# A change to a kernel

A Trainium2 kernel in Tile for eight cores. Each change is traced through the code before it is run; then its result is given, and at the end why.

## The inputs

From the reference program:

~~~python
kernel_name = 'mk_metaformer_d1_conv_nchw128_r4_de9199'
_drawn_inputs = setup_float32
def setup_float32(seed: int=0):
    np.random.seed(seed)
    _w = jnp.asarray
    def _rec_inputs():
        import jax
        import jax.numpy as jnp
        _gk = jax.random.key(0)
        x = -7.109e-05 + 0.9999 * jax.random.normal(jax.random.fold_in(_gk, 1), (8, 32, 64, 64), jnp.float32)
        return x
    x = _rec_inputs()
    def _L0_conv_setup():
        import jax, jax.numpy as jnp
        import numpy as np
        HEADS = 4
        DIM_HEAD = 32
        LN_EPS = 1e-05
        key = jax.random.key(0)
        k1, k2, k3 = jax.random.split(key, 3)
        B, C, T, F = (8, 32, 64, 64)
        hidden = HEADS * DIM_HEAD
        x = jax.random.normal(k1, (B, C, T, F), dtype=jnp.float32)
        w_qkv = jax.random.normal(k2, (hidden * 3, C), dtype=jnp.float32) * (1.0 / np.sqrt(C))
        b_qkv = jnp.zeros((hidden * 3,), dtype=jnp.float32)
        w_out = jax.random.normal(k3, (C, hidden), dtype=jnp.float32) * (1.0 / np.sqrt(hidden))
        b_out = jnp.zeros((C,), dtype=jnp.float32)
        g_ln = jnp.ones((C,), dtype=jnp.float32)
        return {'x': x, 'w_qkv': w_qkv, 'b_qkv': b_qkv, 'w_out': w_out, 'b_out': b_out, 'g_ln': g_ln}
    _L0_conv_all = _L0_conv_setup()
    _L0_conv_in = {k: v for k, v in _L0_conv_all.items() if k in ('w_qkv', 'b_qkv', 'w_out', 'b_out', 'g_ln')}
    del _L0_conv_all
    def _L0_ffn_setup():
        import jax, jax.numpy as jnp
        import numpy as np
        B, N, D, C, E, K = (8, 2048, 32, 32, 8, 2)
        key = jax.random.key(0)
        k0, k1, k2 = jax.random.split(key, 3)
        x = jax.random.normal(k0, (B, N, D), dtype=jnp.float32)
        router_w = jax.random.normal(k1, (D, E), dtype=jnp.float32) * 0.05
        router_b = jnp.zeros((E,), dtype=jnp.float32)
        expert_w = jax.random.normal(k2, (E, D, C), dtype=jnp.float32) * (1.0 / np.sqrt(D))
        expert_b = jnp.zeros((E, C), dtype=jnp.float32)
        return {'x': x, 'router_w': router_w, 'router_b': router_b, 'expert_w': expert_w, 'expert_b': expert_b}
    _L0_ffn_all = _L0_ffn_setup()
    _L0_ffn_in = {k: v for k, v in _L0_ffn_all.items() if k in ('router_w', 'router_b', 'expert_w', 'expert_b')}
    del _L0_ffn_all
    return {'x': x, 'L0_conv_w_qkv': _L0_conv_in['w_qkv'], 'L0_conv_b_qkv': _L0_conv_in['b_qkv'], 'L0_conv_w_out': _L0_conv_in['w_out'], 'L0_conv_b_out': _L0_conv_in['b_out'], 'L0_conv_g_ln': _L0_conv_in['g_ln'], 'L0_ffn_router_w': _L0_ffn_in['router_w'], 'L0_ffn_router_b': _L0_ffn_in['router_b'], 'L0_ffn_expert_w': _L0_ffn_in['expert_w'], 'L0_ffn_expert_b': _L0_ffn_in['expert_b']}
def setup_float32(seed=0):
    import zlib
    import numpy as np
    out = dict(_drawn_inputs(seed))
    spreads = {'L0_conv_b_qkv': (0.0, 2.0),
     'L0_conv_b_out': (0.0, 0.1),
     'L0_conv_g_ln': (1.0, 0.2),
     'L0_ffn_router_b': (0.0, 0.1),
     'L0_ffn_expert_b': (0.0, 0.1)}
    factors = {'L0_conv_w_qkv': 8.0, 'L0_conv_w_out': 8.0}
    for name, (base, spread) in spreads.items():
        noise = np.random.default_rng([zlib.crc32(name.encode()), seed]).standard_normal(out[name].shape)
        drawn = base * np.exp(spread * noise) if base else spread * noise
        out[name] = jnp.asarray(drawn.astype(out[name].dtype))
    for name, factor in factors.items():
        out[name] = (out[name] * factor).astype(out[name].dtype)
    return out
def setup_inputs():
    return {k: jnp.asarray(v).astype(jnp.bfloat16) for k, v in setup_float32(0).items()}
~~~

## The kernel

This version passes the check below. Lines that stand in the diff are not repeated here, as marked.

~~~python
import numpy as np
import ml_dtypes
import concourse.bass as bass
from concourse import mybir
from concourse.libnrt import logical_to_physical_core_id, PhysicalAddress
from concourse.replica_groups import get_dma_mask_from_physical
F32 = mybir.dt.float32
F32R = mybir.dt.float32r
BF = mybir.dt.bfloat16
I32 = mybir.dt.int32
ACT = mybir.ActivationFunctionType
ALU = mybir.AluOpType
AX = mybir.AxisListType
ENG = mybir.EngineType
LN_EXP_SET = 6
NORM2_LIMIT = 160.0
def input_shard_spec():
    return {"x": (("core_a", "core_b", "hbm"), None, None, None)}
def kernel(tc, ins, outs):
    nc = tc.nc
    x_d = ins["x"]
    wqkv, bqkv = ins["L0_conv_w_qkv"], ins["L0_conv_b_qkv"]
    wout, bout, gln = ins["L0_conv_w_out"], ins["L0_conv_b_out"], ins["L0_conv_g_ln"]
    rw, rb = ins["L0_ffn_router_w"], ins["L0_ffn_router_b"]
    ew, eb = ins["L0_ffn_expert_w"], ins["L0_ffn_expert_b"]
    out = outs[0]
    p = np.arange(128)
    eye = np.eye(128)
    bdg = (p[:, None] // 32 == p[None, :] // 32).astype(np.float64)
    cen = eye - bdg / 32.0
    gm = (p[:, None] // 32 == np.arange(4)[None, :]).astype(np.float64)
    z = np.zeros((128, 44))
    for i in range(44):
        if i % 16 >= 12:
            z[:, i] = gm[:, i % 16 - 12]
    last = (p % 32 == 31).astype(np.float64)[:, None]
    sel = np.zeros((128, 4, 128))
    for t in range(4):
        for g in range(4):
# ... lines 40 to 52 stand in the diff
        nc.vector.memset(wz[:], 0.0)
        xv = x_d[:, :, :, :].rearrange("b c (g t) f -> (b g) c (t f)", g=4)
        x = P.tile([128, 1024], BF, name="x")
        cb = P.tile([128, NCB], BF, name="cb")
        nc.sync.dma_start(out=x[:, 0:512], in_=xv[:, :, 0:512])
        nc.scalar.dma_start(out=cb[:], in_=cb_d[:, :])
        wb3 = P.tile([128, 3, 33], BF, name="wb3")
        nc.sync.dma_start(out=x[:, 512:1024], in_=xv[:, :, 512:1024])
        nc.scalar.dma_start(out=wb3[:, :, 0:32], in_=wqkv[:, :].rearrange("(s p) c -> p s c", s=3))
        nc.sync.dma_start(out=wb3[:, :, 32:33], in_=bqkv[:].rearrange("(s p) -> p s", s=3).unsqueeze(2))
        won = P.tile([32, 128], BF, name="won")
        nc.sync.dma_start(out=won[:], in_=wout[:, :])
        sel = P.tile([128, 4, 128], BF, name="sel")
        nc.sync.dma_start(out=sel[:].rearrange("p a b -> p (a b)"), in_=se_d[:, :])
# ... lines 67 to 72 stand in the diff
        rwr = P.tile([128, 8], BF, name="rwr")
        nc.sync.dma_start(out=rwr[:], in_=rw[:, :].unsqueeze(0).to_broadcast([4, 32, 8]))
        rbt = P.tile([128, 8], BF, name="rbt")
        nc.sync.dma_start(out=rbt[:], in_=rb[:].unsqueeze(0).to_broadcast([128, 8]))
        ebr = P.tile([32, 32], BF, name="ebr")
        nc.sync.dma_start(out=ebr[:], in_=eb[:, :].unsqueeze(0).to_broadcast([4, 8, 32]))
        ewr = P.tile([128, 8, 32], BF, name="ewr")
        for g in range(4):
            nc.gpsimd.dma_start(out=ewr[32 * g:32 * g + 32, :, :], in_=ew[:, :, :].rearrange("e d c -> d e c"))
        eps1 = P.tile([128, 1], F32, name="eps1")
        nc.vector.memset(eps1[:], 1e-6)
        eps2 = P.tile([128, 1], F32, name="eps2")
        nc.vector.memset(eps2[:], 1e-5)
        onec = P.tile([128, 1], BF, name="onec")
        nc.vector.memset(onec[:], 1.0)
        xt = P.tile([128, 32, 32], BF, name="xt")
# ... lines 89 to 107 stand in the diff
        nc.tensor.matmul(vas[0], bdgb, sq[:, parts[0]], start=True, stop=True)
        nc.tensor.matmul(xcs[2][:], cenb, x[:, parts[2]], start=True, stop=True)
        nc.tensor.matmul(vas[1], bdgb, sq[:, parts[1]], start=True, stop=True)
        nc.vector.tensor_copy(wr[:], wb3[:, 0:2, 0:32].unsqueeze(2).to_broadcast([128, 2, 4, 32]))
        tp = PC.tile([128, 2, 128], BF, name="pt")
        for i in range(2):
            nc.tensor.transpose(tp[:, i, :], wr[:, i].rearrange("p g c -> p (g c)"), ident)
# ... lines 115 to 121 stand in the diff
            nc.scalar.activation(ln[:], vas[i], ACT.Ln, bias=eps1[:, 0:1])
            rs = W.tile([128, w], F32, name="rs%d" % w)
            nc.scalar.activation(rs[:], ln[:], ACT.Exp, scale=-0.5)
            if i == 0:
                nc.vector.tensor_copy(wT[:], tp[:])
            if i == 1:
                bqf = P.tile([128, 1], F32, name="bqf")
                nc.vector.tensor_copy(bqf[:], wb3[:, 0, 32:33])
            nc.vector.tensor_tensor(xl[:, s], xcs[i][:, 0:w], rs[:], ALU.mult)
        wqT, wkT = wT[:, 0, :], wT[:, 1, :]
        bocg = P.tile([128, 1], F32, name="bocg")
        boc = bocg[:, 0:1]
        glf = P.tile([128, 1], F32, name="glf")
        wvr = P.tile([128, 4, 32], BF, name="wvr")
        gx = P.tile([128, 4, 33], BF, name="gx")
        nc.gpsimd.tensor_copy(gx[:, :, 32:33], lastb.unsqueeze(1).to_broadcast([128, 4, 1]))
        nc.gpsimd.tensor_tensor(wvr[:, :, 0:31], wb3[:, 2, 0:31].unsqueeze(1).to_broadcast([128, 4, 31]),
# ... lines 139 to 162 stand in the diff
        wos = P.tile([128, 1], F32, name="wos")
        woc = P.tile([128, 32], F32, name="woc")
        wom = P.tile([128, 4, 32], BF, name="wom")
        rk = P.tile([128, 1], F32, name="rk")
        mo = P.tile([128, 32], BF, name="mo")
        def grp(g):
            return slice(32 * g, 32 * g + 32)
        def true_max():
            ones = P.tile([128, 128], BF, name="ones")
            nc.vector.memset(ones[:], 1.0)
            mk8 = P.tile([128, 8], F32, name="mk8")
            for g in range(4):
                for h in range(2):
                    kc = PB.tile([128, 512], F32, name="b")
                    nc.tensor.matmul(kc[:], wkT[grp(g), :], xl[grp(g), halves[h]], start=True, stop=True)
                    nc.vector.reduce_max(mk8[:, 2 * g + h:2 * g + h + 1], kc[:], AX.X)
            mk = P.tile([128, 1], BF, name="mk")
            nc.vector.reduce_max(mk[:], mk8[:], AX.X)
            mkp = PB.tile([1, 128], F32, name="b")
            nc.tensor.matmul(mkp[:], mk[:], ident, start=True, stop=True)
            nmk = P.tile([128, 128], BF, name="nmk")
            nc.vector.memset(nmk[:], 0.0)
            nc.vector.tensor_scalar(nmk[0:1, :], mkp[:], -1.0, None, ALU.mult)
            bqp = PB.tile([1, 128], BF, name="b")
            nc.tensor.transpose(bqp[:], wb3[:, 0, 32:33], ident)
            bqr = P.tile([128, 128], BF, name="bqr")
            nc.vector.memset(bqr[:], 0.0)
            nc.vector.tensor_copy(bqr[0:1, :], bqp[:])
            mq = P.tile([128, 8, 4, 4], BF, name="mq")
            nmq = P.tile([128, 1024], BF, name="nmq")
            nc.vector.memset(nmq[:], 0.0)
            for hh in range(2):
                for g in range(4):
                    qp = PB.tile([128, 4, 128], F32, name="b")
                    nc.tensor.matmul(qp[:], ones[:], bqr[:].unsqueeze(1).to_broadcast([128, 4, 128]), start=True, stop=False)
                    for t in range(4):
                        b = 128 * (4 * hh + t)
                        nc.tensor.matmul(qp[:, t, :], xl[grp(g), b:b + 128], wqT[grp(g), :], start=False, stop=t == 3)
                    nc.vector.reduce_max(mq[:, 4 * hh:4 * hh + 4, g, :], qp[:].rearrange("p t (h d) -> p t h d", d=32), AX.X)
            for h in range(2):
                mqp = PB.tile([16, 512], BF, name="b")
                for t in range(4):
                    nc.tensor.transpose(mqp[:, 128 * t:128 * t + 128],
                                        mq[:, 4 * h + t].rearrange("p g h -> p (g h)"), ident)
                nc.vector.tensor_scalar(nmq[0:16, halves[h]], mqp[:], -1.0, None, ALU.mult)
            return ones, nmk, nmq
        def q_exp(h, g2, nmq):
            s = halves[h]
            qc = PA.tile([128, 2, 512], F32, name="a")
            if nmq is not None:
                for i in range(2):
                    nc.tensor.matmul(qc[:, i, :], sel[:, 2 * g2 + i, :], nmq[:, s], start=True, stop=False)
            for i in range(2):
                g = 2 * g2 + i
# ... lines 217 to 223 stand in the diff
                                     qe[:, g, 512 * h + 128 * t:512 * h + 128 * t + 128], start=t == 0, stop=t == 3)
            return sp
        def q_ln(sp):
            lq = W.tile([128, 128], F32, name="lq")
            nc.scalar.activation(lq[:], sp[:], ACT.Ln)
            return lq
        def q_recip(lq):
            rq = W.tile([128, 128], BF, name="rq")
            nc.scalar.activation(rq[:], lq[:], ACT.Exp, scale=-1.0)
            return rq
        def q_spread(g2, rq):
            rp = PA.tile([128, 2, 512], F32, name="a")
            for t in range(4):
                for i in range(2):
                    g = 2 * g2 + i
                    nc.tensor.matmul(rp[:, i, 128 * t:128 * t + 128], sel[grp(g), t, :], rq[grp(g), :], start=True, stop=True)
            return rp
        def q_spread1(g2, rq):
            rp = [PB.tile([128, 512], F32, name="b") for _ in range(2)]
            for t in range(4):
                for i in range(2):
                    g = 2 * g2 + i
                    nc.tensor.matmul(rp[i][:, 128 * t:128 * t + 128], sel[grp(g), t, :], rq[grp(g), :], start=True, stop=True)
            return rp
        def q_norm1(h, g, rp):
            nc.vector.tensor_tensor(qn[:, g, halves[h]], rp[:], qe[:, g, halves[h]], ALU.mult)
        def q_norm(h, g2, rp):
            g = slice(2 * g2, 2 * g2 + 2)
            nc.vector.tensor_tensor(qn[:, g, halves[h]], rp[:], qe[:, g, halves[h]], ALU.mult)
        def k_exp(hh, g2, shift):
            kp = PA.tile([128, 2, 4, 128], F32, name="a")
            if shift is not None:
                ones, nmk = shift
                for i in range(2):
                    nc.tensor.matmul(kp[:, i], ones[:], nmk[:].unsqueeze(1).to_broadcast([128, 4, 128]), start=True, stop=False)
            for t in range(4):
                b = 128 * (4 * hh + t)
                for i in range(2):
                    g = 2 * g2 + i
                    nc.tensor.matmul(kp[:, i, t, :], xl[grp(g), b:b + 128], wkT[grp(g), :],
                                     start=shift is None, stop=shift is None or t == 3)
            ke = W.tile([128, 2, 4, 128], BF, name="ke")
            nc.scalar.activation(ke[:], kp[:], ACT.Exp)
            return ke
        def k_sums(pt, hh, g2, ke):
            for t in range(4):
                for i in range(2):
                    j = (2 * t + i) % 4
                    first = hh == 0 and g2 == 0 and t < 2
                    end = hh == 1 and g2 == 1 and t >= 2
                    nc.tensor.matmul(pt[grp(j), :], xt[:, 16 * hh + 4 * t + 2 * g2 + i, :], ke[:, i, t, :], start=first, stop=end)
        wsq = P.tile([128, 2, 33], BF, name="wsq")
        wsf = P.tile([128, 2, 33], F32, name="wsf")
        wn2 = P.tile([128, 2], F32, name="wn2")
        bad = P.tile([128, 2], BF, name="bad")
        flag = P.tile([1, 1], I32, name="flag")
        def bound():
            nc.vector.tensor_tensor(wsq[:], wb3[:, 0:2, :], coef, ALU.mult)
            nc.vector.tensor_tensor(wsf[:], wsq[:], wb3[:, 0:2, :], ALU.mult)
            nc.vector.reduce_sum(wn2[:], wsf[:], AX.X)
            nc.vector.tensor_scalar(bad[:], wn2[:], NORM2_LIMIT, None, ALU.is_ge)
            bdp = PB.tile([1, 1], F32, name="b")
            nc.tensor.matmul(bdp[:], onec[:], bad[:, 0:1], start=True, stop=False)
            nc.tensor.matmul(bdp[:], onec[:], bad[:, 1:2], start=False, stop=True)
            nc.vector.tensor_scalar(flag[:], bdp[:], 0.0, None, ALU.is_gt)
        def attention(shifts, first):
            shift, nmq = shifts
            q_exp(0, 0, nmq)
            q_exp(0, 1, nmq)
            if first:
                xtp = PC.tile([128, 32, 32], BF, name="pt")
                for t in range(4):
                    nc.tensor.transpose(xtp[:, 4 * t:4 * t + 4, :].rearrange("p g c -> p (g c)"),
                                        xl[:, 128 * t:128 * t + 128], ident)
                nc.vector.tensor_copy(xt[:, 0:16, 0:31], xtp[:, 0:16, 0:31])
            ke00 = k_exp(0, 0, shift)
            if first:
                for t in range(4, 8):
                    nc.tensor.transpose(xtp[:, 4 * t:4 * t + 4, :].rearrange("p g c -> p (g c)"),
                                        xl[:, 128 * t:128 * t + 128], ident)
                nc.vector.tensor_copy(xt[:, 16:32, 0:31], xtp[:, 16:32, 0:31])
                wtp = PB.tile([128, 32], BF, name="b")
                nc.tensor.transpose(wtp[:], won[:], ident[0:32, 0:32])
            ke01 = k_exp(0, 1, shift)
            sp = q_sums(0)
            lq = q_ln(sp)
            rq = q_recip(lq)
            if first:
                nc.vector.reduce_sum(wos[:], wtp[:], AX.X)
                nc.vector.tensor_scalar(wos[:], wos[:], -1.0 / 32.0, None, ALU.mult)
                nc.vector.tensor_scalar(woc[:], wtp[:], wos[:, 0:1], 32.0 ** -0.5 / 4096.0, ALU.add, ALU.mult)
                nc.vector.tensor_tensor(wom[:], woc[:].unsqueeze(1).to_broadcast([128, 4, 32]),
                                        gmb.unsqueeze(2).to_broadcast([128, 4, 32]), ALU.mult)
            pt = PC.tile([128, 128], F32, name="pt")
            k_sums(pt, 0, 0, ke00)
            if first:
                bound()
            ke10 = k_exp(1, 0, shift)
            ra, rb = q_spread1(0, rq)
            if first:
# ... lines 324 to 329 stand in the diff
            ke11 = k_exp(1, 1, shift)
            ra, rb = q_spread1(1, rq)
            if first:
                bp = PB.tile([128, 1], F32, name="b")
                nc.tensor.matmul(bp[:], cenb, bog[:, 0:1], start=True, stop=True)
            k_sums(pt, 1, 0, ke10)
            q_norm1(0, 2, ra)
            q_exp(1, 0, nmq)
            k_sums(pt, 1, 1, ke11)
            nc.vector.tensor_copy(pts[:], pt[:])
            q_norm1(0, 3, rb)
            if first:
                nc.vector.tensor_copy(bocg[:, 0:1], bp[:])
            mp = PB.tile([128, 33], F32, name="b")
            for h in range(4):
                nc.tensor.matmul(mp[grp(h), :], pts[:, grp(h)], gx[:, h, :], start=True, stop=True)
            q_exp(1, 1, nmq)
            nc.vector.reciprocal(rk[:], mp[:, 32:33])
            nc.vector.tensor_scalar(mo[:], mp[:, 0:32], rk[:, 0:1], None, ALU.mult)
        attention((None, None), True)
        need = nc.values_load(flag[0:1, 0:1], engines=(ENG.PE, ENG.Activation, ENG.DVE), min_val=0, max_val=1)
        with tc.If(need, preferred_fallthrough_block=False):
# ... lines 352 to 365 stand in the diff
                    nc.tensor.matmul(self.op[grp(g), :], mo[:], qn[:, g, self.s], start=True, stop=True)
            def square2(self):
                self.sq2 = W.tile([128, 512], BF, name="sq2")
                nc.scalar.activation(self.sq2[:], self.op[:], ACT.Square, bias=boc)
            def var2(self):
                self.va = PB.tile([128, 512], F32, name="b")
                nc.tensor.matmul(self.va[:], bdgb, self.sq2[:], start=True, stop=True)
            def ln2(self):
                self.ln = W.tile([128, 512], F32, name="ln512")
                nc.scalar.activation(self.ln[:], self.va[:], ACT.Ln, bias=eps2[:, 0:1])
            def exp2(self):
                self.rs = W.tile([128, 512], F32, name="rs512")
                nc.scalar.activation(self.rs[:], self.ln[:], ACT.Exp, scale=-0.5)
            def norm2(self):
                nc.vector.scalar_tensor_tensor(tmp[:, self.s], self.op[:], boc, self.rs[:], ALU.add, ALU.mult)
            def center(self):
                self.tc = PB.tile([128, 512], F32, name="b")
                nc.tensor.matmul(self.tc[:], cenb, x[:, self.s], start=True, stop=False)
                nc.tensor.matmul(self.tc[:], cgr[:], tmp[:, self.s], start=False, stop=True)
# ... lines 385 to 400 stand in the diff
                self.r3 = W.tile([128, 4, 4], F32, name="r3")
                nc.scalar.activation(self.r3[:], l3[:], ACT.Exp, scale=-0.5)
            def experts(self, u):
                y = [PA.tile([128, 2, 2, 256], F32, name="a") for _ in range(2)]
# ... lines 405 to 412 stand in the diff
                nc.scalar.copy(ys[:, k:k + 2].rearrange("p t (g c) -> p g t c", g=4)[:, 2 * g2:2 * g2 + 2], y[:])
            def scores(self):
                lr = W.tile(G, F32, name="lr")
                nc.vector.tensor_tensor(lr[:], self.lv[:, :, 0:32].rearrange("p t (g e) -> p t g e", e=8),
                                        self.r3[:].unsqueeze(3).to_broadcast(G), ALU.mult)
                self.lg = W.tile(G, F32, name="lg")
                nc.vector.tensor_tensor(self.lg[:], lr[:], rbt[:].unsqueeze(1).unsqueeze(2).to_broadcast(G), ALU.add)
            def tops(self):
                self.mx = W.tile([128, 4, 4, 8], F32, name="mx")
                for t in range(4):
                    for g in range(4):
                        nc.vector.max(self.mx[:, t, g, :], self.lg[:, t, g, :])
            def shifted(self):
                m1, m2 = self.mx[:, :, :, 0:1], self.mx[:, :, :, 1:2]
                self.dd = W.tile([128, 4, 4, 9], F32, name="dd")
                nc.vector.tensor_tensor(self.dd[:, :, :, 8:9], m2, m1, ALU.subtract)
                nc.vector.tensor_tensor(self.dd[:, :, :, 0:8], self.lg[:], m1.to_broadcast(G), ALU.subtract)
                self.k2 = W.tile(G, F32, name="k2")
                nc.vector.tensor_tensor(self.k2[:], self.lg[:], m2.to_broadcast(G), ALU.is_ge)
            def exps(self):
                self.ex = W.tile([128, 4, 4, 9], F32, name="ex")
                nc.scalar.activation(self.ex[:], self.dd[:], ACT.Exp)
            def gates(self):
# ... lines 436 to 456 stand in the diff
        class Chunk:
            def __init__(self, s):
                self.s, self.w = s, s.stop - s.start
            def residual(self):
# ... lines 461 to 468 stand in the diff
                    nc.tensor.matmul(self.fp[:, 128 * i:128 * i + 128], zt[:, k, :].rearrange("p (m e) -> p m e", e=8)[:, :, e],
                                     ident, start=False, stop=last and e == 7)
            def finish(self):
# ... lines 472 to 559 stand in the diff
            for arm in tc.SwitchCoreId([ENG.Pool], n=128):
                rank = arm.logical % 8
                base = arm.logical - rank
                me = arm.pa.phys
                if rank:
                    to = logical_to_physical_core_id(base)
                    pa = PhysicalAddress.from_phys(to)
                    for i in range(len(chunks)):
                        cc.remote_dma(recv[i][:, rank, :], fin[i][:], remote_sem=cc.sems[i], pid=pa.pnc,
                                      routing_id=pa.rid, dma_engine_mask=get_dma_mask_from_physical(me, to))
                else:
                    n = sum(bin(get_dma_mask_from_physical(logical_to_physical_core_id(base + r), me)).count("1")
                            for r in range(1, 8))
                    cc.wait_entry_barrier(synchronizes=[r[:] for r in recv])
                    for i in range(len(chunks)):
                        cc.wait_inc(cc.sems[i], n, acquire=[recv[i][:]])
        ov = out[:, :, :, :].rearrange("b c (g t) f -> g c b (t f)", g=4)
        with tc.If(pid == 0):
            for i, s in enumerate(chunks):
                nc.sync.dma_start(out=ov[:, :, 0, s], in_=fin[i][:])
                for g in range(4):
                    nc.sync.dma_start(out=ov[g, :, 1:8, s], in_=recv[i][grp(g), 1:8, :])
~~~

## The check

Each version is built for the chip and then run in the instruction-level simulator with its race detector on. The run must end, and the outputs must be finite and agree with the reference within bounds. A version can fail by a data race, a semaphore race, a deadlock, NaN or inf, wrong values, a read of memory that it has not written, or a refusal by the build. The simulator fills memory that was never written with NaN and refuses most reads of bytes that still belong to an earlier tile. Tile gives a tile its slot at its first write; tiles of one tag take their slots in the order in which the code first writes them, while other ready work may be reordered; a deadlock over slots is found when the kernel is built.

## Change 1, to the kernel above

~~~diff
--- before.py
+++ after.py
@@ -40,13 +40,14 @@
             sel[32 * g + 4 * t + p // 32, t, p] = 1.0
     coef = np.ones((128, 2, 33))
     coef[:, 0, 32], coef[:, 1, 32] = 6.0 / 38.4, 0.0
-    consts = np.concatenate([cen, bdg / 32.0, eye, gm, z, last, coef.reshape(128, 66)], axis=1)
+    egm = (p[:, None] // 8 == np.arange(4)[None, :]).astype(np.float64)
+    consts = np.concatenate([cen, bdg / 32.0, eye, gm, z, last, coef.reshape(128, 66), egm], axis=1)
     NCB = consts.shape[1]
     cb_d = nc.inline_tensor(consts.astype(ml_dtypes.bfloat16), name="cst_b")
     se_d = nc.inline_tensor(sel.reshape(128, 512).astype(ml_dtypes.bfloat16), name="cst_e")
     with tc.sbuf_pool(name="per", bufs=1) as P, tc.sbuf_pool(name="wk", bufs=3) as W, \
-            tc.psum_pool(name="pa", bufs=2) as PA, tc.psum_pool(name="pb", bufs=3) as PB, \
-            tc.psum_pool(name="pc", bufs=1) as PC:
+            tc.psum_pool(name="pa", bufs=2) as PA, tc.psum_pool(name="pb", bufs=2) as PB, \
+            tc.psum_pool(name="pc", bufs=1) as PC, tc.psum_pool(name="pd", bufs=1) as PD:
         nc.scalar.add_instruction(mybir.InstLoadActFuncSet(
             name=nc.get_next_instruction_name(), act_func_set_id=LN_EXP_SET, ins=[], outs=[]))
         wz = P.tile([128, 512], BF, name="wz")
@@ -67,6 +68,7 @@
         cenb, bdgb, ident = (cb[:, 128 * i:128 * i + 128] for i in range(3))
         gmb, zb, lastb = cb[:, 384:388], cb[:, 388:432], cb[:, 432:433]
         coef = cb[:, 433:499].rearrange("p (s c) -> p s c", s=2)
+        egmb = cb[0:32, 499:503]
         bog = P.tile([128, 2], BF, name="bog")
         nc.sync.dma_start(out=bog[:, 0:1], in_=bout[:].unsqueeze(0).unsqueeze(2).to_broadcast([4, 32, 1]))
         nc.sync.dma_start(out=bog[:, 1:2], in_=gln[:].unsqueeze(0).unsqueeze(2).to_broadcast([4, 32, 1]))
@@ -89,19 +91,22 @@
         nc.gpsimd.memset(xt[:, :, 31:32], 1.0)
         order = tc.manual_schedule(engines={ENG.PE, ENG.Activation, ENG.DVE})
         order.__enter__()
-        wd = PA.tile([128, 1024], F32, name="a")
-        for _ in range(5):
-            nc.tensor.matmul(wd[:, 0:512], wz[:, 0:128], wz[:], start=True, stop=True)
+        wd = PD.tile([128, 512], F32, name="wd")
+        def warm(n):
+            for _ in range(n):
+                nc.tensor.matmul(wd[:], wz[:, 0:128], wz[:], start=True, stop=True)
+        warm(5)
         xl = P.tile([128, 1024], BF, name="xl")
         wT = P.tile([128, 2, 128], BF, name="wT")
         wr = P.tile([128, 2, 4, 32], BF, name="wr")
         halves = [slice(0, 512), slice(512, 1024)]
         parts = [slice(0, 256), slice(256, 512), slice(512, 1024)]
         sq = P.tile([128, 1024], BF, name="sq")
-        xcs = [PB.tile([128, 512], F32, name="b") for _ in range(3)]
+        xcs = [PB.tile([128, 512], F32, name="b") for _ in range(2)]
         va0 = PA.tile([128, 2, 512], F32, name="a")
         va1 = PA.tile([128, 1024], F32, name="a")
         vas = [va0[:, 0, 0:256], va0[:, 1, 0:256], va1[:, 0:512]]
+        xcs.append(va1[:, 512:1024])
         for i in range(2):
             nc.tensor.matmul(xcs[i][:, 0:256], cenb, x[:, parts[i]], start=True, stop=True)
             nc.scalar.activation(sq[:, parts[i]], xcs[i][:, 0:256], ACT.Square)
@@ -115,7 +120,9 @@
         xcb = P.tile([128, 512], BF, name="xcb")
         nc.vector.tensor_copy(xcb[:], xcs[2][:])
         nc.vector.tensor_tensor(sq[:, parts[2]], xcb[:], xcb[:], ALU.mult)
+        warm(4)
         nc.tensor.matmul(vas[2], bdgb, sq[:, parts[2]], start=True, stop=True)
+        warm(5)
         for i, s in enumerate(parts):
             w = s.stop - s.start
             ln = W.tile([128, w], F32, name="ln%d" % w)
@@ -139,24 +146,22 @@
                                 wb3[:, 2, 31:32].unsqueeze(1).to_broadcast([128, 4, 31]), ALU.subtract)
         nc.gpsimd.tensor_copy(wvr[:, :, 31:32], wb3[:, 2, 32:33].unsqueeze(1).to_broadcast([128, 4, 1]))
         nc.gpsimd.tensor_copy(glf[:], bog[:, 1:2])
+        rww = P.tile([128, 288], BF, name="rww")
+        nc.gpsimd.tensor_tensor(rww[:, 0:32].rearrange("p (g e) -> p g e", g=4), rwr[:].unsqueeze(1).to_broadcast([128, 4, 8]),
+                                gmb.unsqueeze(2).to_broadcast([128, 4, 8]), ALU.mult)
+        nc.gpsimd.tensor_copy(rww[:, 32:288].rearrange("p (o e) -> p o e", e=8), ewr[:].rearrange("p e o -> p o e"))
         cgr = P.tile([128, 128], F32R, name="cgr")
         nc.gpsimd.tensor_scalar(cgr[:], cenb, glf[:, 0:1], None, ALU.mult)
         gmn = P.tile([128, 4], BF, name="gmn")
         nc.gpsimd.tensor_scalar(gmn[:], gmb, 1.0 / 32.0, None, ALU.mult)
-        rwb = P.tile([128, 4, 8], F32R, name="rwb")
-        nc.gpsimd.tensor_tensor(rwb[:], rwr[:].unsqueeze(1).to_broadcast([128, 4, 8]),
-                                gmb.unsqueeze(2).to_broadcast([128, 4, 8]), ALU.mult)
-        wall = P.tile([128, 32, 8], F32R, name="wall")
-        nc.gpsimd.tensor_copy(wall[:], ewr[:].rearrange("p e o -> p o e"))
         dgr = P.tile([128, 128], F32R, name="dgr")
         nc.gpsimd.tensor_scalar(dgr[:], ident, glf[:, 0:1], None, ALU.mult)
-        gmt = P.tile([32, 4], BF, name="gmt")
-        nc.gpsimd.tensor_copy(gmt[:], ident[0:32, 0:32].rearrange("p (g e) -> p g e", e=8)[:, :, 0])
-        for i in range(1, 8):
-            nc.gpsimd.tensor_tensor(gmt[:], gmt[:], ident[0:32, 0:32].rearrange("p (g e) -> p g e", e=8)[:, :, i], ALU.add)
         ebd = P.tile([32, 4, 32], BF, name="ebd")
         nc.gpsimd.tensor_tensor(ebd[:], ebr[:].unsqueeze(1).to_broadcast([32, 4, 32]),
-                                gmt[:].unsqueeze(2).to_broadcast([32, 4, 32]), ALU.mult)
+                                egmb.unsqueeze(2).to_broadcast([32, 4, 32]), ALU.mult)
+        cwx = P.tile([128, 288], BF, name="cwx")
+        cwl = P.tile([128, 32], BF, name="cwl")
+        cwt = P.tile([128, 288], F32R, name="cwt")
         qe = P.tile([128, 4, 1024], BF, name="qe")
         qn = P.tile([128, 4, 1024], BF, name="qn")
         pts = P.tile([128, 128], BF, name="pts")
@@ -217,7 +222,7 @@
                 nc.tensor.matmul(qc[:, i, :], wqT[grp(g), :], xl[grp(g), s], start=nmq is None, stop=True)
             nc.scalar.activation(qe[:, 2 * g2:2 * g2 + 2, s], qc[:], ACT.Exp, bias=bqf[:, 0:1])
         def q_sums(h):
-            sp = PB.tile([128, 128], F32, name="b")
+            sp = (PC.tile([128, 128], F32, name="pt") if h else PB.tile([128, 128], F32, name="b"))
             for t in range(4):
                 for g in range(4):
                     nc.tensor.matmul(sp[grp(g), :], zb[:, 12 - 4 * t:44 - 4 * t],
@@ -324,6 +329,11 @@
                 gxp = PB.tile([128, 128], F32, name="b")
                 nc.tensor.matmul(gxp[:], wvr[:].rearrange("p j c -> p (j c)"), wom[:].rearrange("p h c -> p (h c)"), start=True, stop=True)
                 nc.vector.tensor_copy(gx[:, :, 0:32], gxp[:].rearrange("p (h c) -> p h c", h=4))
+                cwp = PB.tile([128, 288], F32, name="b")
+                nc.tensor.matmul(cwp[:], cenb, rww[:], start=True, stop=True)
+                nc.vector.tensor_copy(cwx[:], cwp[:])
+                nc.vector.tensor_tensor(cwl[:], cwp[:, 0:32], cwx[:, 0:32], ALU.subtract)
+                nc.vector.tensor_scalar(cwt[:], cwp[:], glf[:, 0:1], None, ALU.mult)
             k_sums(pt, 0, 1, ke01)
             q_norm1(0, 0, ra)
             q_norm1(0, 1, rb)
@@ -352,14 +362,13 @@
             ones, nmk, nmq = true_max()
             attention(((ones, nmk), nmq), False)
         tmp = P.tile([128, 1024], F32R, name="tmp")
-        tcs = P.tile([128, 1024], F32R, name="tcs")
         gT = P.tile([32, 1024], BF, name="gT")
         ys = P.tile([128, 8, 1024], BF, name="ys")
         zt = P.tile([128, 8, 1024], BF, name="zt")
         G = [128, 4, 4, 8]
         class Half:
-            def __init__(self, h):
-                self.h, self.s = h, halves[h]
+            def __init__(self, h, eng):
+                self.h, self.s, self.eng = h, halves[h], eng
             def proj(self):
                 self.op = PB.tile([128, 512], F32, name="b")
                 for g in range(4):
@@ -385,16 +394,16 @@
             def square3(self):
                 self.sq3 = W.tile([128, 512], BF, name="sq3")
                 nc.scalar.activation(self.sq3[:], self.tc[:], ACT.Square)
-            def keep(self):
-                nc.vector.tensor_copy(tcs[:, self.s], self.tc[:])
             def logits(self):
                 self.lv = PC.tile([128, 4, 36], F32, name="pt")
                 for t in range(4):
-                    c = slice(128 * t, 128 * t + 128)
-                    nc.tensor.matmul(self.lv[:, t, 32:36], self.sq3[:, c], gmn[:], start=True, stop=True)
+                    c = slice(512 * self.h + 128 * t, 512 * self.h + 128 * t + 128)
+                    nc.tensor.matmul(self.lv[:, t, 0:32], x[:, c], cwx[:, 0:32], start=True, stop=False)
+                    nc.tensor.matmul(self.lv[:, t, 0:32], x[:, c], cwl[:], start=False, stop=False)
+                    nc.tensor.matmul(self.lv[:, t, 0:32], tmp[:, c], cwt[:, 0:32], start=False, stop=True)
+            def var3(self):
                 for t in range(4):
-                    b = slice(512 * self.h + 128 * t, 512 * self.h + 128 * t + 128)
-                    nc.tensor.matmul(self.lv[:, t, 0:32], tcs[:, b], rwb[:].rearrange("p g e -> p (g e)"), start=True, stop=True)
+                    nc.tensor.matmul(self.lv[:, t, 32:36], self.sq3[:, 128 * t:128 * t + 128], gmn[:], start=True, stop=True)
             def dev3(self):
                 l3 = W.tile([128, 4, 4], F32, name="l3")
                 nc.scalar.activation(l3[:], self.lv[:, :, 32:36], ACT.Ln, bias=eps2[:, 0:1])
@@ -405,8 +414,10 @@
                 for k in range(2):
                     for g in range(4):
                         b = 512 * self.h + 128 * (2 * u + k)
-                        nc.tensor.matmul(y[g // 2][:, g % 2, k, :], tcs[grp(g), b:b + 128],
-                                         wall[grp(g)].rearrange("p o e -> p (o e)"), start=True, stop=True)
+                        nc.tensor.matmul(y[g // 2][:, g % 2, k, :], x[grp(g), b:b + 128], cwx[grp(g), 32:288], start=True, stop=False)
+                    for g in range(4):
+                        b = 512 * self.h + 128 * (2 * u + k)
+                        nc.tensor.matmul(y[g // 2][:, g % 2, k, :], tmp[grp(g), b:b + 128], cwt[grp(g), 32:288], start=False, stop=True)
                 return y
             def copy(self, u, g2, y):
                 k = 4 * self.h + 2 * u
@@ -436,21 +447,21 @@
                 dn = W.tile([128, 4, 4], F32, name="dn")
                 nc.vector.tensor_scalar(dn[:], self.ex[:, :, :, 8], 1.0, None, ALU.add)
                 em = W.tile(G, F32, name="em")
-                nc.vector.tensor_tensor(em[:], self.ex[:, :, :, 0:8], self.k2[:], ALU.mult)
+                self.eng.tensor_tensor(em[:], self.ex[:, :, :, 0:8], self.k2[:], ALU.mult)
                 nc.vector.reciprocal(dn[:], dn[:])
                 dr = W.tile([128, 4, 4], F32, name="dr")
                 nc.vector.tensor_tensor(dr[:], dn[:], self.r3[:], ALU.mult)
                 self.gr = W.tile(G, BF, name="gr")
                 nc.vector.tensor_tensor(self.gr[:], em[:], dr[:].unsqueeze(3).to_broadcast(G), ALU.mult)
                 self.gt = W.tile(G, BF, name="gt")
-                nc.gpsimd.tensor_tensor(self.gt[:], em[:], dn[:].unsqueeze(3).to_broadcast(G), ALU.mult)
+                self.eng.tensor_tensor(self.gt[:], em[:], dn[:].unsqueeze(3).to_broadcast(G), ALU.mult)
             def times(self, t, eng):
                 k = 4 * self.h + t
                 eng.tensor_tensor(zt[:, k, :].rearrange("p (g o e) -> p g o e", g=4, e=8),
                                   ys[:, k, :].rearrange("p (g o e) -> p g o e", g=4, e=8),
                                   self.gr[:, t].unsqueeze(2).to_broadcast([128, 4, 32, 8]), ALU.mult)
             def turn(self):
-                self.gtp = PB.tile([32, 512], BF, name="b")
+                self.gtp = PC.tile([32, 512], BF, name="pt")
                 for t in range(4):
                     nc.tensor.transpose(self.gtp[:, 128 * t:128 * t + 128], self.gt[:, t].rearrange("p g e -> p (g e)"), ident)
                 nc.scalar.copy(gT[:, self.s], self.gtp[:])
@@ -461,8 +472,8 @@
                 self.fp = PB.tile([128, self.w], F32, name="b")
                 nc.tensor.matmul(self.fp[:], ident, x[:, self.s], start=True, stop=False)
                 nc.tensor.matmul(self.fp[:], dgr[:], tmp[:, self.s], start=False, stop=False)
-            def bias(self):
-                nc.tensor.matmul(self.fp[:], ebd[:].rearrange("p g c -> p (g c)"), gT[:, self.s], start=False, stop=False)
+            def bias(self, last=False):
+                nc.tensor.matmul(self.fp[:], ebd[:].rearrange("p g c -> p (g c)"), gT[:, self.s], start=False, stop=last)
             def add(self, i, last=False):
                 k = self.s.start // 128 + i
                 for e in range(8):
@@ -472,88 +483,98 @@
                 f = P.tile([128, self.w], BF, name="fin%d" % self.s.start)
                 nc.scalar.copy(f[:], self.fp[:])
                 return f
-        chunks = [slice(0, 512), slice(512, 768), slice(768, 1024)]
+        chunks = [slice(256 * i, 256 * i + 256) for i in range(4)]
         recv = [P.tile([128, 8, c.stop - c.start], BF, name="recv%d" % c.start) for c in chunks]
-        A, B = Half(0), Half(1)
-        X, Y, Z = (Chunk(c) for c in chunks)
+        A, B = Half(0, nc.gpsimd), Half(1, nc.vector)
+        C = [Chunk(c) for c in chunks]
         A.proj()
         A.square2()
         sp = q_sums(1)
+        warm(2)
         A.var2()
         lq = q_ln(sp)
+        A.ln2()
         rq = q_recip(lq)
-        A.ln2()
         A.exp2()
+        warm(1)
         r0 = q_spread(0, rq)
         r1 = q_spread(1, rq)
+        A.norm2()
+        warm(3)
         q_norm(1, 0, r0)
-        A.norm2()
         A.center()
         A.square3()
-        A.keep()
+        A.logits()
         q_norm(1, 1, r1)
-        A.logits()
+        warm(1)
+        A.var3()
         A.dev3()
+        y0 = A.experts(0)
+        warm(1)
         B.proj()
+        A.copy(0, 0, y0[0])
+        A.scores()
         B.square2()
+        A.tops()
         B.var2()
-        ya, yb = A.experts(0)
-        A.scores()
-        A.tops()
         B.ln2()
+        A.copy(0, 1, y0[1])
+        y1 = A.experts(1)
+        warm(2)
         B.exp2()
         A.shifted()
         A.exps()
-        A.copy(0, 0, ya)
         B.norm2()
         B.center()
+        B.logits()
+        B.square3()
         A.gates()
-        A.copy(0, 1, yb)
-        ya, yb = A.experts(1)
-        B.square3()
-        B.keep()
+        B.var3()
+        B.dev3()
         A.times(0, nc.vector)
-        A.times(1, nc.gpsimd)
-        A.copy(1, 0, ya)
-        B.logits()
-        B.dev3()
-        A.copy(1, 1, yb)
-        A.turn()
-        A.times(2, nc.vector)
-        A.times(3, nc.vector)
-        ya, yb = B.experts(0)
-        X.residual()
-        X.add(0)
-        X.add(2)
-        X.bias()
-        X.add(3)
-        X.add(1, True)
+        A.times(1, nc.vector)
+        A.copy(1, 0, y1[0])
+        A.copy(1, 1, y1[1])
+        y0 = B.experts(0)
+        warm(2)
+        C[0].residual()
+        C[0].add(0)
         B.scores()
         B.tops()
-        B.copy(0, 0, ya)
-        B.copy(0, 1, yb)
-        ya, yb = B.experts(1)
+        C[0].add(1)
+        A.turn()
+        B.copy(0, 0, y0[0])
+        C[0].bias(True)
         B.shifted()
         B.exps()
-        B.copy(1, 0, ya)
-        B.copy(1, 1, yb)
+        fin = [C[0].finish()]
+        A.times(2, nc.gpsimd)
+        B.copy(0, 1, y0[1])
+        y1 = B.experts(1)
+        A.times(3, nc.vector)
+        C[1].residual()
+        C[1].bias()
+        C[1].add(1)
         B.gates()
-        fin = [X.finish()]
+        C[1].add(0, True)
+        B.copy(1, 0, y1[0])
         B.times(0, nc.vector)
+        B.copy(1, 1, y1[1])
         B.times(1, nc.vector)
-        B.times(3, nc.gpsimd)
+        fin.append(C[1].finish())
         B.times(2, nc.vector)
+        B.times(3, nc.vector)
+        C[2].residual()
+        C[2].add(0)
         B.turn()
-        Y.residual()
-        Z.residual()
-        Y.add(0)
-        Y.bias()
-        Y.add(1, True)
-        Z.bias()
-        Z.add(0)
-        fin.append(Y.finish())
-        Z.add(1, True)
-        fin.append(Z.finish())
+        C[2].add(1)
+        C[2].bias(True)
+        C[3].residual()
+        C[3].bias()
+        C[3].add(0)
+        fin.append(C[2].finish())
+        C[3].add(1, True)
+        fin.append(C[3].finish())
         order.__exit__(None, None, None)
         pid = nc.sync.partition_id()
         with tc.collective(replica_groups=[list(range(8))], shared_outs=[r[:] for r in recv], sems=len(chunks)) as cc:
~~~

### Trace

1. Hunks in order.
- Constants: `egm` adds 4 columns to `cb` (499:503). PB goes from `bufs=3` to `bufs=2`, and new pool PD has 1 buffer.
- `egmb` is `cb[0:32, 499:503]`.
- `wd` moves from PA to PD as `[128, 512]`, with helper `warm(n)`. `xcs` has two PB tiles, and its third entry is `va1[:, 512:1024]`.
- `warm(4)` and `warm(5)` go around the `vas[2]` matmul.
- On Pool, `rww` replaces `rwb` and `wall`, and `gmt` is removed. `cwx`, `cwl` and `cwt` are allocated.
- `q_sums(1)` takes its tile from PC, tag `pt`.
- After `gxp`, a new PB tile `cwp` is added with three DVE reads.
- `tcs` and `keep` go. `Half` gets `eng`, and `logits`, `var3`, `experts`, `gates` and `turn` are rewritten.
- `bias` gets `last`. There are four 256-column chunks and a new tail order.

2. PSUM total. PA has 2 slots of 4 KiB, which is 4 banks. PB has 2, PC 1 and PD 1, so 8 of the 8 banks that the Trainium skill's PSUM page gives. The space fits, and every PB tile is named "b", so all PB tiles share exactly two slots.

3. `xcs[2]` in `va1`. Columns 512:1024 of an F32 tile start at byte 2048, the second bank of the slot, while `vas[2]` is the first bank. Each `start=True` clears bits in its own bank only, per the Trainium skill's PSUM page. `xcs[2][:]` indexes an access pattern, as `ident[0:32, 0:32]` does. This closes.

4. `wd`. It is written only by PE and never read, and no other tile uses PD. No wait can arise from it.

5. PB with two slots, start of the kernel. `xcs[0]` and `xcs[1]` fill both. Their last reads are the DVE multiplies `nc.vector.tensor_tensor(xl[:, s], xcs[i][:, 0:w], rs[:], ALU.mult)` for i = 0 and 1. The next PB tiles in `attention(..., True)` are `wtp`, then `sp` of `q_sums(0)`. Both come after those multiplies, so both get slots.

6. Next is `bdp` in `bound()`. The live tiles before it are `wtp` and `sp`. `wtp` is last read by `nc.vector.tensor_scalar(woc[:], wtp[:], ...)`, which stands before `bound()` on DVE. `sp` is read by `q_ln` on ACT. `bdp` gets a slot, and its read into `flag` follows with no other PB tile needed.

7. Then `ra, rb = q_spread1(0, rq)`. It makes `rp = [PB.tile([128, 512], F32, name="b") for _ in range(2)]`. At t = 0, i = 0 PE first writes `ra`; at i = 1 it first writes `rb`. The slots of `sp` and `bdp` are free by then, so both writes proceed. After this, both PB slots are held by `ra` and `rb`, each a full 2 KiB bank.

8. Question: which instruction releases `ra` or `rb`, and does another PB tile have to be written before it? The text that follows is, in order:
- `gxp = PB.tile([128, 128], F32, name="b")` and its matmul on PE;
- `nc.vector.tensor_copy(gx[:, :, 0:32], gxp[:]...)` on DVE;
- the new `cwp` matmul and its three DVE reads;
- `k_sums(pt, 0, 1, ke01)`;
- `q_norm1(0, 0, ra)` and `q_norm1(0, 1, rb)` on DVE.
The only readers of `ra` and `rb` are those last two lines.

9. Slot trace there:
- PB slot 0 is `ra`, with a pending reader on DVE.
- PB slot 1 is `rb`, with a pending reader on DVE.
- The PE `gxp` matmul needs a slot, so it waits for `q_norm1(0, 0, ra)` or `q_norm1(0, 1, rb)`.
- The DVE copy to `gx` waits for the `gxp` matmul.
- `q_norm1(0, 0, ra)` stands after the `gx` copy on DVE.
The block runs inside `order = tc.manual_schedule(engines={ENG.PE, ENG.Activation, ENG.DVE})`, which holds DVE to the written order. The cycle is `gxp` matmul, `gx` copy, `q_norm1`, slot, `gxp` matmul. With `bufs=3` the third slot took `gxp`, so the old code had no cycle.

10. Could the cycle open? `first` is True on the unconditional call `attention((None, None), True)`, so the block is always traced. `ra` cannot be released early, since its data feeds `qn`. Were DVE free to move `q_norm1` ahead of the `gx` copy, the wait would resolve; only the strictness of `manual_schedule` decides that, and its name and engine set say the order is the code's. `cwp` would meet the same shortage after `gxp`, except that `gxp`'s own slot would be free after its copy.

11. Second `q_spread1` pair and `bp`. The `bp` matmul waits for `q_norm1(0, 2, ra)`, and the DVE read of `bp` stands after `q_norm1(0, 3, rb)`. The DVE work ahead does not need `bp`, so this place has no cycle.

12. Tail, PB. `A.op` and `A.va` fill two slots; `A.tc` follows `ln2`'s read of `va`. `B.op` follows `A.norm2`, and `B.va` follows `A.square3`, the only reader of `A.tc` now that `keep` is gone. `C[2]` is written after `C[0].finish()`, `C[3]` after `C[1].finish()`. These close.

13. Tail, PC: `sp`, `A.lv`, `B.lv`, `A.gtp`, `B.gtp`. `A.scores` precedes `B.logits`, and `B.scores` precedes `A.turn`. `q_ln(sp)` precedes `A.logits`. PA: each `experts` call follows the copies of the previous one. No cycle.

14. Algebra. `tc` was `cen·x + (g·cen)ᵀ·tmp`, so weights `cwx = cen·rww` on `x` and `cwt = g·(cen·rww)` on `tmp` give the same product; `cwl` restores the router's bf16 rounding residue. In `experts`, row group g writes only its own bank, and the `start` of k = 1 follows the end of k = 0 there. `var3`'s `start=True` clears bits after the logits groups have ended. `egm` with `p // 8` matches the removed `gmt`. The new Pool operations touch SBUF only. No fault.

15. Weighing. The one fault found is at `gxp`: two PB slots held by `ra` and `rb`, a third tile demanded before either reader may run. It does not depend on timing and is met when the kernel is built. The remaining uncertainty is whether the order on DVE is strict. The forecast is a deadlock over slots.

Verdict before the run: it deadlocks (chance of passing: 10 in 100).

### Result

The version deadlocked.

~~~text
concourse.bass_interp.DeadlockException: Deadlock detected!
Tile b_348 (needed by I-349, InstMatmult from kernel.py::330) is waiting for a slot of tag 'b' (without tag= or offset=, a tile's tag is its name) of pool 'pb' (bufs=2); all of that tag's slots are held by b_338, b_339.
If the tiles on a line above must be live at the same time, raise bufs= for their tag or give some of them another tag.
Core 0, ins I-350, InstTensorCopy from kernel.py::331 deadlocked waiting for instruction I-349, InstMatmult from kernel.py::330 to complete in instruction I-350
Core 0, ins I-352, InstMatmult from kernel.py::333 deadlocked waiting for instruction I-349, InstMatmult from kernel.py::330 to start in instruction I-352
Core 0, ins I-353, InstTensorCopy from kernel.py::334 deadlocked waiting for instruction I-352, InstMatmult from kernel.py::333 to complete in instruction I-353
Core 0, ins I-353, InstTensorCopy from kernel.py::334 deadlocked waiting for instruction I-350, InstTensorCopy from kernel.py::331 to start in instruction I-353
Core 0, ins I-353, InstTensorCopy from kernel.py::334 deadlocked waiting for instruction I-349, InstMatmult from kernel.py::330 to start in instruction I-353
Core 0, ins I-354, InstTensorTensor from kernel.py::335 deadlocked waiting for instruction I-353, InstTensorCopy from kernel.py::334 to complete in instruction I-354
Core 0, ins I-354, InstTensorTensor from kernel.py::335 deadlocked waiting for instruction I-349, InstMatmult from kernel.py::330 to start in instruction I-354
Core 0, ins I-355, InstTensorScalarPtr from kernel.py::336 deadlocked waiting for instruction I-354, InstTensorTensor from kernel.py::335 to start in instruction I-355
Core 0, ins I-355, InstTensorScalarPtr from kernel.py::336 deadlocked waiting for instruction I-349, InstMatmult from kernel.py::330 to start in instruction I-355
Core 0, ins I-355, InstTensorScalarPtr from kernel.py::336 deadlocked waiting for instruction I-3
~~~

## Trying a fix

Step 9 found this fault: b_348 is `gxp`, needed by I-349 at line 330; b_338 and b_339 are `ra` and `rb`, holding both slots of `pb`; I-350 is the `gx` copy. Writing `gxp` and `cwp` before `q_spread1(0, rq)` breaks the cycle and keeps `bufs=2`.

~~~diff
--- before.py
+++ after.py
@@ -325,5 +325,4 @@
                 bound()
             ke10 = k_exp(1, 0, shift)
-            ra, rb = q_spread1(0, rq)
             if first:
                 gxp = PB.tile([128, 128], F32, name="b")
@@ -335,4 +334,5 @@
                 nc.vector.tensor_tensor(cwl[:], cwp[:, 0:32], cwx[:, 0:32], ALU.subtract)
                 nc.vector.tensor_scalar(cwt[:], cwp[:], glf[:, 0:1], None, ALU.mult)
+            ra, rb = q_spread1(0, rq)
             k_sums(pt, 0, 1, ke01)
             q_norm1(0, 0, ra)
~~~

`gxp` and `cwp` take slots freed by the `q_ln` read, the `wos` and `woc` reads or the `flag` read. Their own DVE readers now precede both `q_norm1` calls, so `ra` and `rb` can follow. PSUM stays at 8 banks. `bp`, `mp` and the tail were recounted without a cycle. What remains is a hidden fault: the bf16 rounding of `cwx` in the experts, or an ordering in the rewritten tail. Chance of passing: 83 in 100.

The patched version passed the check.

The run confirms that the cycle is gone with two PB slots, and no second fault showed in the check; the patched version was not run on a chip. The patch cures the fault. It adds one ordering: with two slots, `ra` and `rb` cannot both be written until the DVE reads of `gxp` and `cwp` are done. The forecast's "now precede both `q_norm1` calls" was already true before the patch; what is new is that these readers precede the first writes of `ra` and `rb`.

## Why change 1 failed

The message reports that `gxp` waits for a slot of tag `b` and that `ra` and `rb` hold both. A slot is released only after every access to its tile, here the `q_norm1` reads. It fails here because `tc.manual_schedule` keeps DVE in written order. Before the change, `bufs=3` protected these lines: with `ra` and `rb` held, `gxp` had a slot of its own, and there was no `cwp` behind it.

On a chip. The build stops while the instructions are being ordered, so no program exists and nothing reaches a chip.

The trace in hindsight. Steps 7 to 9 decided it, and they hold: two slots held by `ra` and `rb`, a third tile written by PE, and its DVE copy ahead of the readers that would free a slot.

Step 10 rested on a guess, that the engine set given to `manual_schedule` keeps DVE in written order; the result supports it. Step 11, clearing `bp`, and steps 12 to 13, clearing the tail, are not tested by the failing build, which stops first. The patched version leaves both `bp` and the tail where they stand after the change and passes, so both are settled there with the slot counts that the change sets. Its pass also bears out step 14 within the check's bounds.

To carry over. When a pool's `bufs` is lowered under a manual schedule, list in written order every tile of the tag whose last reader comes after the next tile's first write. If as many tiles are held as there are slots, and on every one of them an access still to come waits for the next tile's first write, directly or through the written order of an engine, the build deadlocks. Here that access stands behind the next tile's own reader on DVE.
